# A change to a kernel

A Trainium2 kernel in raw Bass. Each change is traced through the code before it is run; then its result is given, and at the end why.

## The inputs

From the reference program:

~~~python
kernel_name = 'mk_adj_resnorm_d2_adj_r2_9432c3'
~~~

The reference program's inputs, by name, type and shape:

~~~text
x: float32 [5120, 64]
adj: float32 [5120, 5120]
L0_gnn_W_u: float32 [64, 64]
L0_gnn_diag_u: float32 [2048]
L0_gnn_par_u: float32 [2]
L0_gnn_W_i: float32 [64, 64]
L0_gnn_diag_i: float32 [3072]
L0_gnn_par_i: float32 [2]
L0_gnn_ln_gamma: float32 [64]
L0_gnn_ln_beta: float32 [64]
L1_gnn_W: float32 [64, 64]
L1_gnn_b: float32 [64]
~~~

## The kernel

This version passes the check below.

~~~python
import concourse.bass as bass
from concourse import mybir
from contextlib import ExitStack
N = 5120
F = 64
P = 128
NB = N // P
JW = 512
JB = JW // P
NJ = N // JW
CB = 4
NQ = NB // CB
GB = 8
NG = NB // GB
RES = 2
USERS = 2048 // P
HS = NG * JB
Q32 = 32
NS = 13
NU = NG * (NJ - 1)
SPARE = NB // CB * RES - NS
T_UNITS = 4
ACT_MOVES = [(1, 0), (2, 1), (3, 2), (0, 3), (2, 0), (1, 3), (3, 1)]
DVE_MOVES = [(0, 0), (1, 1), (2, 2), (3, 3)]
DMA_MOVES = [(0, 1), (1, 2), (2, 3), (3, 0), (0, 2)]
EPS = 1e-5
NORMS = [("h", 0)] + [v for g in range(1, NG) for v in (("h", g), ("y", g - 1))] + [("y", NG - 1)]
ROOT_AFTER = [9, 12, 14, 16, 18, 19]
WARM = 4
def build(nc, x, adj, W_u, diag_u, par_u, W_i, diag_i, par_i, gamma, beta, W1, b1, out):
    f32 = mybir.dt.float32
    bf16 = mybir.dt.bfloat16
    ALU = mybir.AluOpType
    ACT = mybir.ActivationFunctionType
    AX = mybir.AxisListType.X
    x_rows = x.rearrange("(b p) f -> p b f", p=P)
    out_rows = out.rearrange("(b p) f -> p b f", p=P)
    adj_rows = adj.rearrange("(b p) j -> p b j", p=P)
    ctx = ExitStack()
    with ctx:
        def sb(name, shape, dt=f32):
            return ctx.enter_context(nc.sbuf_tensor(name, shape, dt))
        def sem(name):
            return ctx.enter_context(nc.semaphore(name))
        slot = [sb(f"slot{i}", [P, CB, JW]) for i in range(NS)]
        cut = [sb(f"cut{i}", [P, 4, 2, JW]) for i in range(2)]
        turned = [sb(f"turned{i}", [P, 4, 2, JW]) for i in range(2)]
        WB = CB // RES
        X = sb("X", [P, NB, F])
        E = sb("E", [P, NB, F])
        T = [sb(f"T{i}", [P, JB, F + 1]) for i in range(2)]
        spare_of = [v[:, :, :, :].rearrange("p c h j -> p (c h j)") for v in (*cut, *turned)]
        spare = [spare_of[i // 2][:, i % 2 * CB * JW:(i % 2 + 1) * CB * JW].rearrange("p (b j) -> p b j", b=CB)
                 for i in range(SPARE)]
        adjT = [spare_of[3][:, (2 + i) * 2 * JW:(3 + i) * 2 * JW].rearrange("p (e j) -> p e j", e=2)
                for i in range(2)]
        turn = [sb(f"turn{i}", [P, JW]) for i in range(2)]
        xT = turn[1][:, :]
        Y = [sb(f"Y{i}", [P, GB, F]) for i in range(2)]
        C = sb("C", [P, GB, F])
        SQ = sb("SQ", [P, GB, F])
        ident = sb("ident", [P, P])
        fold = sb("fold", [P, F])
        fold_t = sb("fold_t", [P, F + 1])
        zeros = sb("zeros", [P, 512], bf16)
        Wd = sb("Wd", [P, 3, 2 * F])
        gamma_b = sb("gamma_b", [P, F])
        beta_b = sb("beta_b", [P, F])
        bias_b = sb("bias_b", [P, F])
        par = sb("par", [P, 4])
        par2 = sb("par2", [P, 2])
        diag = sb("diag", [NB, P])
        scale = sb("scale", [P, NB])
        deg = sb("deg", [P, NB])
        dinv = sb("dinv", [P, NB])
        mask = sb("mask", [P, NB])
        rsum = sb("rsum", [P, GB])
        var = sb("var", [P, GB])
        std = sb("std", [P, GB])
        rstd = sb("rstd", [P, GB])
        h_rstd = [sb(f"h_rstd{i}", [P, GB]) for i in range(2)]
        bank = [ctx.enter_context(nc.psum_tensor(f"bank{i}", [P, 512], f32)) for i in range(8)]
        half = [slice(0, F), slice(F, 2 * F)]
        t_acc = bank[5]
        t_turn = bank[5][:, 0:JB * (F + 1)].rearrange("p (b f) -> p b f", f=F + 1)
        h_turn = bank[5][:, :].rearrange("p (b f) -> p b f", f=F)
        o_turn = [bank[4 + i][:, 0:JB * F].rearrange("p (b f) -> p b f", f=F) for i in range(2)]
        tr = [bank[6], bank[7]]
        xT_ps = bank[6]
        xw_ps = bank[7][:, :].rearrange("p (b f) -> p b f", f=F)
        x_loaded = [sem(f"x_loaded{g}") for g in range(NG)]
        consts_loaded = sem("consts_loaded")
        weights_loaded = sem("weights_loaded")
        slot_loaded = [sem(f"slot_loaded{i}") for i in range(NS)]
        spare_loaded = [sem(f"spare_loaded{i}") for i in range(SPARE)]
        chunk_summed = sem("chunk_summed")
        chunk_cut = sem("chunk_cut")
        moved_act = sem("moved_act")
        moved_dve = sem("moved_dve")
        moved_dma = [sem(f"moved_dma{i}") for i in range(2)]
        turned_used = sem("turned_used")
        chunk_swept = sem("chunk_swept")
        out_stored = [sem(f"out_stored{i}") for i in range(2)]
        pool_chain = sem("pool_chain")
        weights_zeroed = sem("weights_zeroed")
        ident_ready = sem("ident_ready")
        fold_ready = sem("fold_ready")
        zeros_ready = sem("zeros_ready")
        ones_ready = sem("ones_ready")
        diagT_done = sem("diagT_done")
        xT_done = sem("xT_done")
        xT_ready = sem("xT_ready")
        xw_done = sem("xw_done")
        e_ready = sem("e_ready")
        z_ready = sem("z_ready")
        residual_ready = sem("residual_ready")
        t_done = sem("t_done")
        tT_ready = sem("tT_ready")
        t_turned = sem("t_turned")
        t_ready = sem("t_ready")
        tr_done = sem("tr_done")
        adjT_ready = [sem(f"adjT_ready{i}") for i in range(2)]
        h_done = sem("h_done")
        hT_ready = sem("hT_ready")
        h_turned = sem("h_turned")
        h_read = sem("h_read")
        h_squared = sem("h_squared")
        h_rstd_ready = sem("h_rstd_ready")
        var_ready = sem("var_ready")
        root_ready = sem("root_ready")
        normed = sem("normed")
        x1_ready = sem("x1_ready")
        dinv_sum = sem("dinv_sum")
        dinv_root = sem("dinv_root")
        acc_done = sem("acc_done")
        oT_ready = sem("oT_ready")
        o_turned = sem("o_turned")
        o_read = sem("o_read")
        o_centred = sem("o_centred")
        o_squared = sem("o_squared")
        o_var = sem("o_var")
        o_root = sem("o_root")
        out_ready = sem("out_ready")
        dve_chain = sem("dve_chain")
        finish_chain = sem("finish_chain")
        def feat(v, n=GB):
            return v[:, :].unsqueeze(1).to_broadcast([P, n, F])
        def rows(v, n=GB, f=F):
            return v.unsqueeze(2).to_broadcast([P, n, f])
        def chunk(step, q):
            return slot[(step * NQ + q) % NS]
        def loads_before(i):
            return len(range(i, NJ * NQ, NS))
        def resident(s, q):
            if s == 0 and q < SPARE:
                return spare[q], spare_loaded[q], 1
            i = ((NJ - RES + s) * NQ + q) % NS
            return slot[i][:, :, :], slot_loaded[i], loads_before(i)
        pair = [resident(m % RES, m // RES)[0].rearrange("p b j -> p (b j)").rearrange("p (b j) -> p b j", b=WB)
                for m in range(RES * NQ)]
        block = ctx.enter_context(nc.Block())
        @block.sync
        def _(sp):
            def load(view, landed, q, J):
                sp.dma_start(view, adj_rows[:, q * CB:(q + 1) * CB, J * JW:(J + 1) * JW]).then_inc(landed, 16)
            for c in range(NJ * NQ):
                if c >= NS:
                    n = c - NS
                    if n % NQ == NQ - 1:
                        sp.wait_ge(t_done, n // NQ + 1)
                    else:
                        sp.wait_ge(chunk_summed, n // NQ * (NQ - 1) + n % NQ + 1)
                    sp.wait_ge(chunk_cut, c - NS + 1)
                load(slot[c % NS][:, :, :], slot_loaded[c % NS], c % NQ, (c // NQ + RES) % NJ)
                if c == 0:
                    sp.wait_ge(weights_loaded, 16 * 6)
                    sp.wait_ge(consts_loaded, 16 * 7)
            sp.wait_ge(turned_used, NU)
            for q in range(SPARE):
                load(spare[q], spare_loaded[q], q, 0)
            for k in range(1, NJ // RES):
                for m in range(RES * NQ):
                    s, q = m % RES, m // RES
                    if k == 1 and q == NQ - 1:
                        sp.wait_ge(acc_done, s + 1)
                    elif k == 1:
                        sp.wait_ge(chunk_swept, m + 1)
                    else:
                        sp.wait_ge(chunk_swept, RES * (NQ - 1) + (k - 2) * RES * NQ + m + 1)
                    sp.dma_start(pair[m], adj_rows[:, m * WB:(m + 1) * WB, k * RES * JW:(k + 1) * RES * JW])\
                      .then_inc(resident(s, q)[1], 16)
        @block.gpsimd
        def _(pool):
            chain = [0]
            def link(ins):
                chain[0] += 1
                ins.then_inc(pool_chain, 1)
                pool.wait_ge(pool_chain, chain[0])
            def put(v, value, pattern, base):
                return nc.gpsimd.affine_select(out=v, in_=v, compare_op=ALU.not_equal, fill=value,
                                               base=base, pattern=pattern, channel_multiplier=1)
            nc.gpsimd.memset(Wd[:, :, :], 0.0).then_inc(weights_zeroed, 1)
            link(nc.gpsimd.memset(ident[:, :], 0.0))
            put(ident[:, :], 1.0, [[-1, P]], 0).then_inc(ident_ready, 1)
            nc.gpsimd.memset(E[:, :, F - 1:F], 1.0).then_inc(ones_ready, 1)
            nc.gpsimd.memset(zeros[:, :], 0.0).then_inc(zeros_ready, 1)
            link(nc.gpsimd.memset(fold[:, :], 0.0))
            link(put(fold[:, :], 1.0, [[-1, F]], 0))
            put(fold[:, :], 1.0, [[-1, F]], -F).then_inc(fold_ready, 1)
            link(nc.gpsimd.memset(fold_t[:, :], 0.0))
            link(nc.gpsimd.memset(fold_t[:, F - 1:F], -1.0))
            for h in range(2):
                link(put(fold_t[:, 0:F - 1], 1.0, [[-1, F - 1]], -h * F))
                link(put(fold_t[:, F - 1:F], 0.0, [[0, 1]], -(h * F + F - 1)))
                put(fold_t[:, F:F + 1], 1.0, [[0, 1]], -(h * F + F - 1)).then_inc(fold_ready, 1)
                pool.wait_ge(fold_ready, 2 + h)
            pool.wait_ge(consts_loaded, 16 * 7)
            for g in range(NG):
                pool.wait_ge(e_ready, g + 1)
                Xg = X[:, g * GB:(g + 1) * GB, :]
                link(nc.gpsimd.tensor_scalar(Xg, Xg, 2.0, None, ALU.mult))
                nc.gpsimd.tensor_tensor(Xg, Xg, feat(beta_b), ALU.add).then_inc(residual_ready, 1)
            def norm_h(g):
                Yg = Y[g % 2][:, :, :]
                pool.wait_ge(h_read, g + 1)
                nc.gpsimd.tensor_tensor(SQ[:, :, :], Yg, Yg, ALU.mult).then_inc(h_squared, 1)
                pool.wait_ge(h_rstd_ready, g + 1)
                link(nc.gpsimd.tensor_tensor(Yg, Yg, rows(h_rstd[g % 2][:, :]), ALU.mult))
                link(nc.gpsimd.tensor_tensor(Yg, Yg, feat(gamma_b), ALU.mult))
                if g == 0:
                    pool.wait_ge(residual_ready, NG)
                nc.gpsimd.tensor_tensor(Yg, Yg, X[:, g * GB:(g + 1) * GB, :], ALU.add).then_inc(normed, 1)
            for g in range(NG):
                norm_h(g)
        @block.scalar
        def _(act):
            for g in range(NG):
                act.dma_start(X[:, g * GB:(g + 1) * GB, :], x_rows[:, g * GB:(g + 1) * GB, :])\
                   .then_inc(x_loaded[g], 16)
                if g == 0:
                    act.dma_start(diag[0:USERS, :], diag_u.rearrange("(b p) -> b p", p=P)).then_inc(consts_loaded, 16)
                    act.dma_start(diag[USERS:NB, :], diag_i.rearrange("(b p) -> b p", p=P)).then_inc(consts_loaded, 16)
                    act.dma_start(par[:, 0:2], par_u.unsqueeze(0).to_broadcast([P, 2])).then_inc(consts_loaded, 16)
                    act.dma_start(par[:, 2:4], par_i.unsqueeze(0).to_broadcast([P, 2])).then_inc(consts_loaded, 16)
                    act.wait_ge(weights_zeroed, 1)
                    for i, w in enumerate((W_u, W_i, W1)):
                        for r in range(2):
                            act.dma_start(Wd[r * F:(r + 1) * F, i, r * F:(r + 1) * F], w)\
                               .then_inc(weights_loaded, 16)
            for v, d in ((gamma_b, gamma), (beta_b, beta), (bias_b, b1)):
                act.dma_start(v[:, :], d.unsqueeze(0).to_broadcast([P, F])).then_inc(consts_loaded, 16)
            def copy_xT(n):
                act.wait_ge(xT_done, n + 1)
                nc.scalar.activation(xT, xT_ps[:, :], ACT.Copy).then_inc(xT_ready, 1)
            def copy_adjT(e, n):
                act.wait_ge(tr_done, n + 1)
                nc.scalar.activation(adjT[n % 2][:, e, :], tr[e][:, :], ACT.Copy).then_inc(adjT_ready[e], 1)
            for g in range(NG):
                copy_xT(g)
            for u in range(NU):
                act.wait_ge(chunk_cut, 2 * u + 2)
                if u >= 2:
                    act.wait_ge(turned_used, u - 1)
                for a, c in DMA_MOVES:
                    act.dma_start(turned[u % 2][c * Q32:(c + 1) * Q32, a, :, :], cut[u % 2][a * Q32:(a + 1) * Q32, c, :, :])\
                       .then_inc(moved_dma[u % 2], 16)
                for a, c in ACT_MOVES:
                    nc.scalar.activation(turned[u % 2][c * Q32:(c + 1) * Q32, a, :, :],
                                         cut[u % 2][a * Q32:(a + 1) * Q32, c, :, :], ACT.Copy).then_inc(moved_act, 1)
            act.wait_ge(dinv_sum, 1)
            nc.scalar.activation(dinv[:, :], dinv[:, :], ACT.Sqrt).then_inc(dinv_root, 1)
            def root(n):
                act.wait_ge(var_ready, n + 1)
                nc.scalar.activation(std[:, :], var[:, :], ACT.Sqrt).then_inc(root_ready, 1)
            def copy_hT(g):
                act.wait_ge(h_done, g + 1)
                if g >= 2:
                    act.wait_ge(h_turned, g - 1)
                nc.scalar.activation(turn[g % 2][:, :].rearrange("p (k a r) -> p a k r", k=CB, r=Q32),
                                     bank[g][:, :].rearrange("p (a k r) -> p a k r", k=CB, r=Q32),
                                     ACT.Copy).then_inc(hT_ready, 1)
            for n in range(HS):
                for e in range(2):
                    copy_adjT(e, n)
                if n % JB == 1 and n >= JB:
                    copy_hT(n // JB - 1)
                if n in ROOT_AFTER:
                    root(ROOT_AFTER.index(n))
            copy_hT(NG - 1)
            for g, n in enumerate(range(len(ROOT_AFTER), len(NORMS))):
                root(n)
                if g < 3:
                    copy_xT(NG + g)
            copy_xT(NG + 3)
            copy_xT(NG + 4)
            def copy_oT(J):
                if J < RES:
                    act.wait_ge(acc_done, J + 1)
                    act.wait_ge(h_turned, NG)
                else:
                    act.wait_ge(chunk_swept, RES * (NQ - 1) + J // RES * RES * NQ)
                    act.wait_ge(o_turned, J - RES + 1)
                nc.scalar.activation(turn[J % RES][:, :], bank[J % 4][:, :], ACT.Copy).then_inc(oT_ready, 1)
            def finish(J):
                par_ = J % RES
                act.wait_ge(o_centred, J + 1)
                nc.scalar.activation(Y[0][:, JB:2 * JB, :], Y[0][:, 0:JB, :], ACT.Square).then_inc(o_squared, 1)
                act.wait_ge(o_var, J + 1)
                nc.scalar.activation(std[:, 0:JB], var[:, 0:JB], ACT.Sqrt).then_inc(o_root, 1)
                act.wait_ge(out_ready, J + 1)
                act.dma_start(out_rows[:, J * JB:(J + 1) * JB, :], Y[1][:, par_ * JB:(par_ + 1) * JB, :])\
                   .then_inc(out_stored[par_], 16)
            for k in range(NJ // RES):
                for s in range(RES):
                    copy_oT(k * RES + s)
                for s in range(RES):
                    finish(k * RES + s)
            for i in range(2):
                act.wait_ge(out_stored[i], 16 * (NJ // 2))
        @block.vector
        def _(dve):
            chain = [0]
            def link(ins):
                chain[0] += 1
                ins.then_inc(dve_chain, 1)
                dve.wait_ge(dve_chain, chain[0])
            v = nc.vector
            dve.wait_ge(consts_loaded, 16 * 7)
            link(v.tensor_tensor(par2[:, 0:1], par[:, 0:1], par[:, 1:2], ALU.mult))
            link(v.tensor_tensor(par2[:, 1:2], par[:, 2:3], par[:, 3:4], ALU.mult))
            dve.wait_ge(diagT_done, 1)
            link(v.tensor_scalar(scale[:, 0:USERS], bank[5][:, 0:USERS], par2[:, 0:1], None, ALU.mult))
            link(v.tensor_scalar(scale[:, USERS:NB], bank[5][:, USERS:NB], par2[:, 1:2], None, ALU.mult))
            for g in range(NG):
                b0, b1_ = g * GB, (g + 1) * GB
                dve.wait_ge(xw_done, g + 1)
                link(v.tensor_tensor(C[:, :, :], xw_ps, rows(scale[:, b0:b1_]), ALU.mult))
                link(v.tensor_tensor(C[:, :, :], C[:, :, :], X[:, b0:b1_, :], ALU.add))
                link(v.tensor_reduce(rsum[:, :], C[:, :, :], AX, ALU.add))
                v.scalar_tensor_tensor(E[:, b0:b1_, 0:F - 1], rows(rsum[:, :], GB, F - 1), -1.0 / F,
                                       C[:, :, 0:F - 1], ALU.mult, ALU.add).then_inc(e_ready, 1)
            def copy_tT(step):
                dve.wait_ge(t_done, step + 1)
                v.tensor_copy(turn[0][:, :], t_acc[:, :]).then_inc(tT_ready, 1)
            def copy_t(step, i):
                dve.wait_ge(t_turned, step + 1)
                v.tensor_copy(T[i][:, :, :], t_turn).then_inc(t_ready, 1)
                v.tensor_copy(deg[:, step * JB:(step + 1) * JB], t_turn[:, :, F]).then_inc(t_ready, 1)
            def cut_chunk(c):
                u, h = c // 2, c % 2
                dve.wait_ge(slot_loaded[c % NS], (c // NS + 1) * 16)
                if u >= 2 and h == 0:
                    dve.wait_ge(moved_act, (u - 1) * len(ACT_MOVES))
                    dve.wait_ge(moved_dma[u % 2], u // 2 * len(DMA_MOVES) * 16)
                    dve.wait_ge(moved_dve, (u - 1) * len(DVE_MOVES))
                v.transpose(cut[u % 2][:, :, h, :].rearrange("p c (j k r) -> p j k c r", j=JB, r=Q32),
                            slot[c % NS][:, :, :].rearrange("p k (j c r) -> p j k c r", j=JB, r=Q32))\
                 .then_inc(chunk_cut, 1)
            def move(u):
                dve.wait_ge(chunk_cut, 2 * u + 2)
                if u >= 2:
                    dve.wait_ge(turned_used, u - 1)
                for a, c in DVE_MOVES:
                    v.tensor_copy(turned[u % 2][c * Q32:(c + 1) * Q32, a, :, :],
                                  cut[u % 2][a * Q32:(a + 1) * Q32, c, :, :]).then_inc(moved_dve, 1)
            for c in range(4):
                cut_chunk(c)
            move(0)
            copy_tT(0)
            copy_t(0, 0)
            for u in range(NU):
                turn_due = u % NG == T_UNITS
                step = u // NG + 1
                if turn_due:
                    copy_tT(step)
                if u + 2 < NU:
                    cut_chunk(2 * u + 4)
                if turn_due:
                    copy_t(step, step % 2)
                if u + 2 < NU:
                    cut_chunk(2 * u + 5)
                if u + 1 < NU:
                    move(u + 1)
            dve.wait_ge(t_ready, 2 * NJ)
            late = RES * JB
            link(v.tensor_scalar(mask[:, late:NB], deg[:, 0:NB - late], 1.0, None, ALU.add))
            link(v.tensor_scalar(mask[:, 0:late], deg[:, NB - late:NB], 1.0, None, ALU.add))
            v.tensor_scalar(dinv[:, :], mask[:, :], 1.2e-38, None, ALU.max).then_inc(dinv_sum, 1)
            dve.wait_ge(dinv_root, 1)
            link(v.tensor_scalar(mask[:, :], mask[:, :], 0.0, None, ALU.is_gt))
            link(v.reciprocal(dinv[:, :], dinv[:, :]))
            link(v.tensor_tensor(dinv[:, :], dinv[:, :], mask[:, :], ALU.mult))
            def inverse_std(n, dst):
                v.tensor_scalar(var[:, :], rsum[:, :], 1.0 / F, EPS, ALU.mult, ALU.add).then_inc(var_ready, 1)
                dve.wait_ge(root_ready, n + 1)
                return v.reciprocal(dst, std[:, :])
            def stats_h(g, n):
                dve.wait_ge(h_turned, g + 1)
                v.tensor_copy(Y[g % 2][:, :, :], h_turn).then_inc(h_read, 1)
                if g == NG - 1:
                    make_z(0)
                dve.wait_ge(h_squared, g + 1)
                link(v.tensor_reduce(rsum[:, :], SQ[:, :, :], AX, ALU.add))
                inverse_std(n, h_rstd[g % 2][:, :]).then_inc(h_rstd_ready, 1)
            def norm_y(g, n):
                dve.wait_ge(normed, g + 1)
                Yg = Y[g % 2][:, :, :]
                link(v.tensor_reduce(rsum[:, :], Yg, AX, ALU.add))
                link(v.scalar_tensor_tensor(C[:, :, :], rows(rsum[:, :]), -1.0 / F, Yg, ALU.mult, ALU.add))
                link(v.tensor_tensor(Yg, C[:, :, :], C[:, :, :], ALU.mult))
                link(v.tensor_reduce(rsum[:, :], Yg, AX, ALU.add))
                link(inverse_std(n, rstd[:, :]))
                v.tensor_tensor(X[:, g * GB:(g + 1) * GB, :], C[:, :, :], rows(rstd[:, :]), ALU.mult)\
                 .then_inc(x1_ready, 1)
            def make_z(g):
                dve.wait_ge(xw_done, NG + g + 1)
                v.tensor_tensor(E[:, g * GB:(g + 1) * GB, :], xw_ps, rows(dinv[:, g * GB:(g + 1) * GB]),
                                ALU.mult).then_inc(z_ready, 1)
            for n, (what, g) in enumerate(NORMS):
                if what == "h":
                    stats_h(g, n)
                else:
                    norm_y(g, n)
                if (what, g) == ("y", NG - 2):
                    make_z(1)
            for g in range(2, NG):
                make_z(g)
            def finish(J):
                i = J % RES
                o, sq, r = Y[0][:, 0:JB, :], Y[0][:, JB:2 * JB, :], rstd[:, 0:JB]
                stage = Y[1][:, i * JB:(i + 1) * JB, :]
                blocks = slice(J * JB, (J + 1) * JB)
                def after(n, ins):
                    ins.then_inc(finish_chain, 1)
                    dve.wait_ge(finish_chain, J * 6 + n)
                dve.wait_ge(o_turned, J + 1)
                if J >= 1:
                    dve.wait_ge(out_ready, J)
                v.tensor_tensor(o, o_turn[i], E[:, blocks, :], ALU.add).then_inc(o_read, 1)
                dve.wait_ge(o_read, J + 1)
                after(1, v.tensor_tensor(o, o, rows(dinv[:, blocks], JB), ALU.mult))
                after(2, v.tensor_tensor(o, o, feat(bias_b, JB), ALU.add))
                after(3, v.scalar_tensor_tensor(o, o, 0.0, X[:, blocks, :], ALU.max, ALU.add))
                after(4, v.tensor_reduce(rsum[:, 0:JB], o, AX, ALU.add))
                v.scalar_tensor_tensor(o, rows(rsum[:, 0:JB], JB), -1.0 / F, o, ALU.mult, ALU.add)\
                 .then_inc(o_centred, 1)
                dve.wait_ge(o_squared, J + 1)
                after(5, v.tensor_reduce(rsum[:, 0:JB], sq, AX, ALU.add))
                v.tensor_scalar(var[:, 0:JB], rsum[:, 0:JB], 1.0 / F, EPS, ALU.mult, ALU.add).then_inc(o_var, 1)
                dve.wait_ge(o_root, J + 1)
                after(6, v.reciprocal(r, std[:, 0:JB]))
                if J >= RES:
                    dve.wait_ge(out_stored[i], J // RES * 16)
                v.tensor_tensor(stage, o, rows(r, JB), ALU.mult).then_inc(out_ready, 1)
            for J in range(NJ):
                finish(J)
        @block.tensor
        def _(pe):
            mm = nc.tensor.matmul
            pe.wait_ge(ident_ready, 1)
            pe.wait_ge(consts_loaded, 16 * 7)
            nc.tensor.transpose(bank[5][:, 0:NB], diag[:, :], ident[0:NB, 0:NB]).then_inc(diagT_done, 1)
            pe.wait_ge(weights_loaded, 16 * 6)
            def transpose_rows(g):
                for i in range(GB // 2):
                    b = g * GB + 2 * i
                    last = nc.tensor.transpose(xT_ps[:, i * P:(i + 1) * P],
                                               X[:, b:b + 2, :].rearrange("p b f -> p (b f)"), ident[:, :])
                last.then_inc(xT_done, 1)
            def project(n, w):
                pe.wait_ge(xT_ready, n + 1)
                for i in range(GB // 2):
                    last = mm(bank[7][:, i * P:(i + 1) * P], xT[:, i * P:(i + 1) * P], Wd[:, w, :],
                              start=True, stop=True)
                last.then_inc(xw_done, 1)
            def sweep(acc, view, b):
                return mm(acc[half[b % 2], :], E[:, b, :], view[:, b % CB, :], start=(b < 2), stop=(b >= NB - 2))
            def project_x(g):
                pe.wait_ge(x_loaded[g], 16)
                if g >= 1:
                    pe.wait_ge(xT_ready, g)
                transpose_rows(g)
                if g >= 1:
                    pe.wait_ge(e_ready, g)
                project(g, 0 if g * GB < USERS else 1)
            project_x(0)
            project_x(1)
            pe.wait_ge(zeros_ready, 1)
            for _ in range(WARM):
                for g in range(NG):
                    mm(bank[g][:, :], zeros[:, 0:P], zeros[:, :], start=True, stop=True)
            for g in range(NG):
                if g + 1 < NG and g > 0:
                    project_x(g + 1)
                if g == 0:
                    pe.wait_ge(ones_ready, 1)
                pe.wait_ge(e_ready, g + 1)
                for q in range(g * GB // CB, (g + 1) * GB // CB):
                    pe.wait_ge(slot_loaded[q], 16)
                    for b in range(q * CB, (q + 1) * CB):
                        last = sweep(t_acc, slot[q], b)
                    last.then_inc(chunk_summed if q < NQ - 1 else t_done, 1)
            pe.wait_ge(fold_ready, 3)
            def turn_t(step):
                pe.wait_ge(tT_ready, step + 1)
                for jb in range(JB):
                    last = mm(t_turn[:, jb, :], turn[0][:, jb * P:(jb + 1) * P], fold_t[:, :], start=True, stop=True)
                last.then_inc(t_turned, 1)
            turn_t(0)
            def transpose_adj(n):
                gp, jb = n // JB, n % JB
                for m in range(2 * CB):
                    for e in range(2):
                        last = nc.tensor.transpose(tr[e][:, :].rearrange("p (h a k r) -> p h k a r", h=2, k=CB, r=Q32)
                                                   [:, m // CB, m % CB],
                                                   chunk(NJ - 1, 2 * gp + m // CB)[half[e], m % CB, jb * P:(jb + 1) * P],
                                                   ident[half[e], half[e]])
                last.then_inc(tr_done, 1)
            def turn_h(g):
                pe.wait_ge(hT_ready, g + 1)
                if g >= 1:
                    pe.wait_ge(h_read, g)
                for k in range(CB):
                    last = nc.tensor.transpose(bank[5][:, :].rearrange("p (h k f) -> p k h f", h=2, f=F)[:, k],
                                               turn[g % 2][:, k * P:(k + 1) * P], ident[:, :])
                last.then_inc(h_turned, 1)
            def h_step(step):
                pe.wait_ge(t_ready, step * 2 + 2)
                for gp in range(NG):
                    u = step * NG + gp
                    if gp < T_UNITS:
                        first, last_pair = gp * HS // T_UNITS, (gp + 1) * HS // T_UNITS
                    else:
                        first = last_pair = 0
                    for jb in range(JB):
                        for p in range(first + jb * (last_pair - first) // JB, first + (jb + 1) * (last_pair - first) // JB):
                            q = p // 2
                            if p % 2 == 0:
                                c = (step + 1) * NQ + q
                                pe.wait_ge(slot_loaded[c % NS], (c // NS + 1) * 16)
                            for b in (2 * p, 2 * p + 1):
                                last = sweep(t_acc, chunk(step + 1, q), b)
                            if p == HS - 1:
                                last.then_inc(t_done, 1)
                            elif p % 2 == 1:
                                last.then_inc(chunk_summed, 1)
                        if gp == T_UNITS and jb == 1:
                            turn_t(step + 1)
                        if jb == 0:
                            pe.wait_ge(moved_act, (u + 1) * len(ACT_MOVES))
                            pe.wait_ge(moved_dve, (u + 1) * len(DVE_MOVES))
                            pe.wait_ge(moved_dma[u % 2], (u // 2 + 1) * len(DMA_MOVES) * 16)
                        for h in range(2):
                            last = mm(bank[gp][half[h], :], T[step % 2][:, jb, 0:F],
                                      turned[u % 2][:, :, h, jb * P:(jb + 1) * P],
                                      start=False, stop=False, skip_group_check=True)
                    last.then_inc(turned_used, 1)
            def last_h_step():
                step = NJ - 1
                transpose_adj(0)
                pe.wait_ge(t_ready, step * 2 + 2)
                for n in range(HS):
                    gp, jb = n // JB, n % JB
                    if n % JB == 2 and n >= JB:
                        turn_h(gp - 1)
                    for e in range(2):
                        pe.wait_ge(adjT_ready[e], n + 1)
                    if n + 1 < HS:
                        transpose_adj(n + 1)
                    for h in range(2):
                        last = mm(bank[gp][half[h], :], T[step % 2][:, jb, 0:F],
                                  adjT[n % 2][:, :, h * JW // 2:(h + 1) * JW // 2],
                                  start=False, stop=False, skip_group_check=True)
                    if jb == JB - 1:
                        last.then_inc(h_done, 1)
            pe.wait_ge(xT_ready, NG)
            for step in range(NJ - 1):
                h_step(step)
            last_h_step()
            def transpose_x1(g):
                pe.wait_ge(x1_ready, g + 1)
                pe.wait_ge(xT_ready, NG + g)
                transpose_rows(g)
            def project_x1(g):
                if g >= 1:
                    pe.wait_ge(z_ready, g)
                project(NG + g, 2)
            def out_sweep(s, q):
                view, landed, loads = resident(s, q)
                pe.wait_ge(landed, loads * 16)
                for b in range(q * CB, (q + 1) * CB):
                    last = sweep(bank[s], view, b)
                last.then_inc(chunk_swept if q < NQ - 1 else acc_done, 1)
            def pair_sweep(k, m):
                landed, loads = resident(m % RES, m // RES)[1:]
                pe.wait_ge(landed, (loads + k) * 16)
                for s in range(RES):
                    for b in range(m * WB, (m + 1) * WB):
                        last = mm(bank[(k * RES + s) % 4][half[b % 2], :], E[:, b, :],
                                  pair[m][:, b % WB, s * JW:(s + 1) * JW], start=(b < 2), stop=(b >= NB - 2))
                last.then_inc(chunk_swept, 1)
            def turn_o(J):
                pe.wait_ge(oT_ready, J + 1)
                if J == 0:
                    pe.wait_ge(h_read, NG)
                if J >= RES:
                    pe.wait_ge(o_read, J - RES + 1)
                for jb in range(JB):
                    last = mm(o_turn[J % RES][:, jb, :], turn[J % RES][:, jb * P:(jb + 1) * P], fold[:, :],
                              start=True, stop=True)
                last.then_inc(o_turned, 1)
            def first_round(lo, hi):
                for q in range(lo, hi):
                    pe.wait_ge(z_ready, q * CB // GB + 1)
                    for s in range(RES):
                        out_sweep(s, q)
            transpose_x1(0)
            turn_h(NG - 1)
            project_x1(0)
            transpose_x1(1)
            project_x1(1)
            transpose_x1(2)
            first_round(0, 2)
            project_x1(2)
            transpose_x1(3)
            first_round(2, 4)
            project_x1(3)
            first_round(4, 7)
            transpose_x1(4)
            first_round(7, 8)
            project_x1(4)
            first_round(8, NQ)
            for k in range(1, NJ // RES):
                if k >= 2:
                    pe.wait_ge(oT_ready, (k - 1) * RES)
                for m in range(RES * NQ):
                    pair_sweep(k, m)
                    if m == 1:
                        for s in range(RES):
                            turn_o((k - 1) * RES + s)
            for s in range(RES):
                turn_o(NJ - RES + s)
_INS = ['x', 'adj', 'L0_gnn_W_u', 'L0_gnn_diag_u', 'L0_gnn_par_u', 'L0_gnn_W_i', 'L0_gnn_diag_i',
        'L0_gnn_par_i', 'L0_gnn_ln_gamma', 'L0_gnn_ln_beta', 'L1_gnn_W', 'L1_gnn_b']
def kernel(**inputs):
    import numpy as _np
    import concourse.bacc as _bacc
    from concourse import mybir as _mybir
    from concourse.bass_utils import run_bass_kernel_spmd as _run
    nc = _bacc.Bacc("TRN2", target_bir_lowering=False, num_devices=1)
    arrays, args = {}, []
    for name in _INS:
        a = _np.ascontiguousarray(inputs[name])
        arrays[f"in_{name}_dram"] = a
        args.append(nc.dram_tensor(f"in_{name}_dram", a.shape, _mybir.dt.from_np(a.dtype), kind="ExternalInput").ap())
    args.append(nc.dram_tensor("out_dram", (N, F), _mybir.dt.float32, kind="ExternalOutput").ap())
    build(nc, *args)
    r = _run(nc, [arrays], core_ids=[0])
    return r.results[0]["out_dram"]
~~~

## The check

Each version is built for the chip and then run in the instruction-level simulator with its race detector on. The run must end, and the outputs must be finite and agree with the reference within bounds. A version can fail by a data race, a semaphore race, a deadlock, NaN or inf, wrong values, a read of memory that it has not written, or a refusal by the build. The simulator fills memory that was never written with NaN and refuses most reads of bytes that still belong to an earlier tile. The race detector takes semaphore waits and drains, with what follows from them, as order. Queue order serves between TensorE's matmuls and transposes, except in the row-tile case below; on another engine it does not order a compute instruction's write after an earlier compute instruction's read, whatever the distance. It also counts as data races, when nothing orders them, two engines on one PSUM bank and 32-partition quadrant, reads included; two matmuls from different row tiles of one tiling mode into one bank and quadrant; and two Pool instructions in which different Q7 cores both read or both write the same 16 partitions, the cores being counted from each operand's start partition. A wait on an engine's compute instruction covers its earlier compute instructions. Most reads of SBUF or PSUM bytes last written under another tensor's name are refused, padding included.

## Change 1, to the kernel above

~~~diff
--- before.py
+++ after.py
@@ -22,7 +22,7 @@
 T_UNITS = 4
 ACT_MOVES = [(1, 0), (2, 1), (3, 2), (0, 3), (2, 0), (1, 3), (3, 1)]
 DVE_MOVES = [(0, 0), (1, 1), (2, 2), (3, 3)]
-DMA_MOVES = [(0, 1), (1, 2), (2, 3), (3, 0), (0, 2)]
+POOL_MOVES = [(0, 1), (1, 2), (2, 3), (3, 0), (0, 2)]
 EPS = 1e-5
 NORMS = [("h", 0)] + [v for g in range(1, NG) for v in (("h", g), ("y", g - 1))] + [("y", NG - 1)]
 ROOT_AFTER = [9, 12, 14, 16, 18, 19]
@@ -97,7 +97,7 @@
         chunk_cut = sem("chunk_cut")
         moved_act = sem("moved_act")
         moved_dve = sem("moved_dve")
-        moved_dma = [sem(f"moved_dma{i}") for i in range(2)]
+        moved_pool = sem("moved_pool")
         turned_used = sem("turned_used")
         chunk_swept = sem("chunk_swept")
         out_stored = [sem(f"out_stored{i}") for i in range(2)]
@@ -220,6 +220,13 @@
                 Xg = X[:, g * GB:(g + 1) * GB, :]
                 link(nc.gpsimd.tensor_scalar(Xg, Xg, 2.0, None, ALU.mult))
                 nc.gpsimd.tensor_tensor(Xg, Xg, feat(beta_b), ALU.add).then_inc(residual_ready, 1)
+            for u in range(NU):
+                pool.wait_ge(chunk_cut, 2 * u + 2)
+                if u >= 2:
+                    pool.wait_ge(turned_used, u - 1)
+                for a, c in POOL_MOVES:
+                    nc.gpsimd.tensor_copy(turned[u % 2][c * Q32:(c + 1) * Q32, a, :, :],
+                                          cut[u % 2][a * Q32:(a + 1) * Q32, c, :, :]).then_inc(moved_pool, 1)
             def norm_h(g):
                 Yg = Y[g % 2][:, :, :]
                 pool.wait_ge(h_read, g + 1)
@@ -261,9 +268,6 @@
                 act.wait_ge(chunk_cut, 2 * u + 2)
                 if u >= 2:
                     act.wait_ge(turned_used, u - 1)
-                for a, c in DMA_MOVES:
-                    act.dma_start(turned[u % 2][c * Q32:(c + 1) * Q32, a, :, :], cut[u % 2][a * Q32:(a + 1) * Q32, c, :, :])\
-                       .then_inc(moved_dma[u % 2], 16)
                 for a, c in ACT_MOVES:
                     nc.scalar.activation(turned[u % 2][c * Q32:(c + 1) * Q32, a, :, :],
                                          cut[u % 2][a * Q32:(a + 1) * Q32, c, :, :], ACT.Copy).then_inc(moved_act, 1)
@@ -351,7 +355,7 @@
                 dve.wait_ge(slot_loaded[c % NS], (c // NS + 1) * 16)
                 if u >= 2 and h == 0:
                     dve.wait_ge(moved_act, (u - 1) * len(ACT_MOVES))
-                    dve.wait_ge(moved_dma[u % 2], u // 2 * len(DMA_MOVES) * 16)
+                    dve.wait_ge(moved_pool, (u - 1) * len(POOL_MOVES))
                     dve.wait_ge(moved_dve, (u - 1) * len(DVE_MOVES))
                 v.transpose(cut[u % 2][:, :, h, :].rearrange("p c (j k r) -> p j k c r", j=JB, r=Q32),
                             slot[c % NS][:, :, :].rearrange("p k (j c r) -> p j k c r", j=JB, r=Q32))\
@@ -549,7 +553,7 @@
                         if jb == 0:
                             pe.wait_ge(moved_act, (u + 1) * len(ACT_MOVES))
                             pe.wait_ge(moved_dve, (u + 1) * len(DVE_MOVES))
-                            pe.wait_ge(moved_dma[u % 2], (u // 2 + 1) * len(DMA_MOVES) * 16)
+                            pe.wait_ge(moved_pool, (u + 1) * len(POOL_MOVES))
                         for h in range(2):
                             last = mm(bank[gp][half[h], :], T[step % 2][:, jb, 0:F],
                                       turned[u % 2][:, :, h, jb * P:(jb + 1) * P],
~~~

### Trace

1. The diff, hunk by hunk.
- Hunk 1: `DMA_MOVES` becomes `POOL_MOVES`, same pairs (a, c): (0,1), (1,2), (2,3), (3,0), (0,2).
- Hunk 2: the two semaphores `moved_dma[i]` become one, `moved_pool`.
- Hunk 3: a new Pool loop over u = 0..44 (`NU` = 5·9 = 45), between the residual loop and `norm_h`. It waits on `chunk_cut` and `turned_used`, issues five `nc.gpsimd.tensor_copy` from `cut[u % 2]` to `turned[u % 2]`, each +1 on `moved_pool`.
- Hunk 4: the five `act.dma_start` per u are removed; the waits above them stay.
- Hunk 5: `cut_chunk` waits `moved_pool >= (u - 1) * 5`.
- Hunk 6: `h_step` waits `moved_pool >= (u + 1) * 5`.

2. Are the operands legal? Both are fp32 SBUF tiles, so the PSUM ban on GpSimd does not apply. Each operand is 32 partitions by `[2, 512]`, contiguous, starting at partition 0, 32, 64 or 96. Input and output start on different partitions. The Trainium skill does not say whether the builder refuses such a GpSimd copy; the check's own rule counts cores "from each operand's start partition", which describes operands that do not start at 0. The question rests open as a possible refusal, with nothing printed that shows one. No memory is added, and one semaphore is freed.

3. Is `cut` written before the read? `cut_chunk(c)` writes `cut[u % 2][:, :, h, :]` with c = 2u + h and raises `chunk_cut` by 1. `pool.wait_ge(chunk_cut, 2 * u + 2)` is 2 for u = 0, 46 for u = 22, 90 for u = 44. The vector queue cuts c = 0..3, then 2u+4 and 2u+5 for u = 0..42, ending at c = 89: 90 increments. Both halves of all 128 partitions are written under the name `cut` before Pool reads them.

4. Is `turned` overwritten while TensorE reads it? `pool.wait_ge(turned_used, u - 1)` for u = 2 asks for 1, the increment after unit 0's last matmul on `turned[0]`; for u = 44 it asks 43, unit 42. That is the previous user of the same buffer, so this wait closes it. The 16 pairs of the three move lists still cover every (a, c) once, so `turned` is fully written.

5. Do the `moved_pool` counts hold? PE: u = 0 waits 5, u = 22 waits 115, u = 44 waits 225 = 45·5, the total. DVE before overwriting `cut[u % 2]`: u = 2 waits 5 (unit 0 moved), u = 44 waits 215 (units 0..42). All increments come from one engine, and the check states that a wait on an engine's compute instruction covers its earlier ones, so each value names one instruction. The later `spare` loads wait `turned_used >= NU`, which follows PE's wait for 225; `adjT`, a view of `turned[1]`, is written after `tr_done`, from `transpose_adj(0)`, which TensorE issues after every `h_step`, as before.

6. Can the new position deadlock? Pool first needs `e_ready` 1..5, raised by DVE before any `cut_chunk`. In the loop, unit u needs `chunk_cut` 2u+2, which needs `moved_pool` only up to unit u−2, and `turned_used` u−1, which needs moves up to unit u−2. `residual_ready` is waited only inside `norm_h(0)`. `norm_h` needs `h_read`, after all `h_step`s. No cycle forms.

7. What went with the removed block? Only the `moved_dma` increments; both waiters were rewritten. ScalarE keeps its `chunk_cut` and `turned_used` waits for `ACT_MOVES`.

8. The neighbours on Pool. The five copies of one unit are issued with no `link` and no `pool.wait_ge(moved_pool, ...)` between them. The Trainium skill, GPSIMD Engine Reference, warns that consecutive Pool instructions are no barrier between Q7 cores: each core starts the next instruction once its own share is done. The check counts a race where different cores both read or both write the same 16 partitions, cores counted from each operand's start. A 32-partition operand thus uses core 0 for its first 16 partitions and core 1 for the next 16. For u = 0:
- copy 1 (0,1): reads 0–31, writes 32–63;
- copy 2 (1,2): reads 32–63, writes 64–95;
- copy 3 (2,3): reads 64–95, writes 96–127;
- copy 4 (3,0): reads 96–127, writes 0–31;
- copy 5 (0,2): reads 0–31, writes 64–95.
Shared reads: copies 1 and 5 on partitions 0–15 (core 0 both) and 16–31 (core 1 both). Shared writes: copies 2 and 5 on 64–79 (core 0 both) and 80–95 (core 1 both). Copy 1 writes 32–63 while copy 2 reads them, but these are a write and a read, of different tensors. Every move to or from a given quadrant uses the same cores, also across units, so among the copies the rule finds no pair.

9. The instruction before the loop. It is `nc.gpsimd.tensor_tensor(Xg, Xg, feat(beta_b), ALU.add).then_inc(residual_ready, 1)` for g = 4, on 128 partitions from 0: core k reads and writes 16k..16k+15. Copy 1 of u = 0 writes partitions 32–47 with core 0; the add writes 32–47 with core 2. Copy 2 reads 32–47 with core 0; the add reads them with core 2. Does a wait order them? Between the two stands only `pool.wait_ge(chunk_cut, 2)`. That increment comes from DVE's `cut_chunk(1)`, which waits on `slot_loaded` and earlier DVE work; DVE never waits on `residual_ready`. The `link` in trip g = 4 covers the `tensor_scalar` and everything before it, not the add that follows. The only wait on `residual_ready` is `pool.wait_ge(residual_ready, NG)` in `norm_h(0)`, after all 225 copies. Later waits on `chunk_cut` and `turned_used` follow from `moved_pool`, which covers the add only from unit 2 on. So the add and the copies of units 0 and 1 are unordered, with different cores on the same 16 partitions: the listed Pool race.

10. The instruction after the loop. `norm_h(0)` starts with `pool.wait_ge(h_read, 1)`; `h_read` follows `h_turned`, which TensorE raises after its wait for `moved_pool >= 225`. The last copies are covered there.

11. The earlier Pool operands with other starts: all `put` and `memset` operands start at partition 0, so the passing version never mixed core mappings; the mixed mapping is new with this change.

12. Weighing. Counts, coverage and deadlock close at steps 3 to 6, and the values would match the DMA moves. A refusal of a GpSimd copy between different start partitions is possible but unsupported by any printed line. The race of step 9 has no ordering wait on any schedule and is met at the first copy, (0,1) of u = 0, against the g = 4 residual add. The forecast is a data race between Q7 cores on Pool.

Verdict before the run: it fails with a data race (chance of passing: 14 in 100).

### Result

The version failed with a data race.

~~~text
RaceCondition: Serialization hazard (Pool instruction with Q7 core 2 writing SBUF partitions 32-47 then Pool instruction with Q7 core 0 writing SBUF partitions 32-47): the earlier instruction is Pool instruction #31 and engine Pool is only synchronized with Pool instructions through #30 when the current instruction issues; two Q7 cores both reading, or both writing, the same 16 SBUF partitions at the same time can corrupt data and hang the Pool engine (seen on trn2 hardware). Make the Pool engine wait for the earlier instruction's completion before it issues the current one.
Earlier instruction:
I-559 :  PL TensorTensor wait:S[pool_chain]>=14 out=[dt.float32@X_set+2048:[[2560, 128], [1, 512]]] in=[dt.float32@X_set+2048:[[2560, 128], [1, 512]], dt.float32@beta_b_set:[[64, 128], [0, 8], [1, 64]]] op=AluOpType.add  update:S[residual_ready]++1
Current instruction:
I-561 :  PL TensorCopy wait:S[chunk_cut]>=2 out=[dt.float32@turned0_set+131072:[[4096, 32], [1, 1024]]] in=[dt.float32@cut0_set+1024:[[4096, 32], [1, 1024]]]  update:S[moved_pool]++1
~~~

## Trying a fix

Step 9 found this fault: Pool #31 (I-559) is the g = 4 residual add, core 2 writing partitions 32-47; I-561 is the first copy, core 0 writing them. The repair needs a wait for `residual_ready` at `NG` before the first copy.

~~~diff
--- before.py
+++ after.py
@@ -221,4 +221,5 @@
                 link(nc.gpsimd.tensor_scalar(Xg, Xg, 2.0, None, ALU.mult))
                 nc.gpsimd.tensor_tensor(Xg, Xg, feat(beta_b), ALU.add).then_inc(residual_ready, 1)
+            pool.wait_ge(residual_ready, NG)
             for u in range(NU):
                 pool.wait_ge(chunk_cut, 2 * u + 2)
~~~

The five adds raise `residual_ready` to 5 before the wait in queue order, so it cannot block forever and covers the add and everything earlier. The copies keep one core per 16 partitions, and `h_read` covers the last of them through the 225 moves. No other count changes. The remaining risk is a later fault that the first one hid, such as an ordering lost with the removed DMAs; steps 3 to 6 and 10 show none. Chance of passing: 92 in 100.

The patched version passed the check.

The run confirms that the added `pool.wait_ge(residual_ready, NG)` cures the fault and that nothing was hidden behind it; the patched version was not run on a chip. It gives up only the overlap between the last add and the first copies; the same wait in `norm_h(0)` is redundant. A wait for `residual_ready` at `g + 1` after each add, inside the residual loop, would be another place; no run tested it.

## Why change 1 failed

The deciding rule comes from the check and the message: two different Q7 cores may not both write, or both read, the same 16 partitions unordered, even in different tensors. Before the change every Pool operand started at partition 0, so each partition kept one core and this rule asked for no wait behind the add. The message reports corruption and Pool hangs on trn2.

The trace in hindsight. The forecast of a data race was right, and step 9 decided it. The doubt left open in step 2, a refusal of a GpSimd copy between different start partitions, is settled for this check: the build accepted it and the patched version keeps those copies. Step 8's claim that the copies form no pair among themselves holds in the run too, since the patched version passes with no wait on `moved_pool` between them.

To carry over. When Pool instructions whose operands start at different partitions can be in flight together, map Q7 cores to partitions from each operand's start. Where different cores would both read, or both write, the same 16 partitions, even in different tensors, check that Pool has a wait that covers the earlier instruction, or an explicit drain, before it issues the later one. That wait may be on the earlier instruction's own semaphore, on that of a Pool compute instruction issued after it, or on a semaphore whose increment follows from either.
